# A change to a kernel

A Trainium2 kernel in raw Bass. Each change is traced through the code before it is run; then its result is given, and at the end why.

## The inputs

From the reference program:

~~~python
kernel_name = 'mk_adaln_ffn_d1_seqx_r8_ca1eb2'
~~~

The reference program's inputs, by name, type and shape:

~~~text
x: float32 [64, 32, 512]
cond_128: float32 [64, 128]
L0_cond_W0: float32 [128, 128]
L0_cond_b0: float32 [128]
L0_cond_W1: float32 [128, 128]
L0_cond_b1: float32 [128]
L0_cond_W2: float32 [128, 8]
L0_cond_b2: float32 [8]
L0_cond_weight: float32 [8, 32, 32, 1]
L0_cond_bias_k: float32 [8, 32]
L0_ffn_w_gate: float32 [256, 512]
L0_ffn_s_wgate: float32 [256]
L0_ffn_w_up: float32 [256, 512]
L0_ffn_s_wup: float32 [256]
L0_ffn_w_down: float32 [512, 256]
L0_ffn_s_wdown: float32 [512]
L0_ffn_inv_gate: float32 [512]
L0_ffn_inv_up: float32 [512]
L0_ffn_inv_inter: float32 [256]
~~~

## The kernel

This version passes the check below.

~~~python
from contextlib import ExitStack
import concourse.bass as bass
from concourse import mybir
ALU = mybir.AluOpType
ACT = mybir.ActivationFunctionType
AX_X = mybir.AxisListType.X
F32 = mybir.dt.float32
BF16 = mybir.dt.bfloat16
FP16 = mybir.dt.float16
U16 = mybir.dt.uint16
I32 = mybir.dt.int32
FP16_ONE = 0x3C00
BF16_ONE = 0x3F80
P = 128
QMAX = 127.0
SCALE_FLOOR = 1e-08
SWIGLU_LIMIT = 10.0
HALF_OFFSET = 1536.0
ROUND_MAGIC = 1.5 * 2.0**23 + float(0x6600)
LAG = dict(mix=-1, y=-1, xs=0, amax=2, scale=2, quant=2, turn=3, qT=3, gate_up=3, gate=4, silu=4, siluw=4, up=4,
           inter=4, xi=4, amax_i=5, scale_i=5, quant_i=5, turn_i=6, qiT=6, down=6, res=6)
SCALE_I_SLOT = LAG["scale_i"] - LAG["scale"]
def cond_columns(HID, B, K):
    at, where = 0, {}
    for name, n in (("emb", B), ("w0", HID), ("w1", HID), ("w2", K), ("b0", 1), ("b1", 1)):
        where[name] = (at, at + n)
        at += n
    return where, at
def top_half(ap):
    return ap.bitcast(BF16).rearrange("p (n two) -> p n two", two=2)[:, :, 1]
def low_fp16(ap):
    return ap.bitcast(FP16).rearrange("p (n two) -> p n two", two=2)[:, :, 0]
def adaln_ffn_kernel(nc: bass.Bass, x, cond_pack, b2, mix_stack, ident, w_gate_up, w_down, rows, out):
    ROWS, H = x.shape
    B, K = b2.shape
    C = ROWS // B
    G = P // C
    T = ROWS // P
    I = w_down.shape[0]
    HC, IC = H // P, I // P
    HID = P
    cols, cond_width = cond_columns(HID, B, K)
    WARM_COLUMNS = 512
    WGU_LOADS = 2
    PARTS = 3
    QUAD = 32
    STACK = PARTS * QUAD
    MIX_WIDTH = C * C + C
    MIX_CUTS = (0, MIX_WIDTH // 2, MIX_WIDTH)
    SLOTS = T + SCALE_I_SLOT
    DRAIN = T - 1 + LAG["quant"] + 1
    LAST = T - 1
    AHEAD = LAG["gate_up"]
    UP_HALVES = 2
    TWO_READERS = (0, LAST)
    FIRST_HALVES = (slice(0, H // 2), slice(H // 2, H))
    XS_BUFS, Y_BUFS, RES_BUFS, XI_BUFS = 4, 4, 4, 3
    x_tiles = x.rearrange("(t p) h -> t p h", p=P)
    out_tiles = out.rearrange("(t p) h -> t p h", p=P)
    with ExitStack() as ctx:
        def sb(name, shape, dt=F32):
            return ctx.enter_context(nc.sbuf_tensor(name, shape, dt))
        def sem(name):
            return ctx.enter_context(nc.semaphore(name))
        cond = sb("cond", [P, cond_width])
        b2_sb = sb("b2_sb", [B, K])
        mix = sb("mix", [STACK, MIX_WIDTH])
        eyes = sb("eyes", [P, 2 * P], U16)
        eye16 = eyes[:, 0:P].bitcast(FP16)
        eye_bf = eyes[0:B, P:P + B].bitcast(BF16)
        wgu = sb("wgu", [P, PARTS, HC, 2 * I])
        wd = sb("wd", [P, PARTS, IC, H])
        row_sb = sb("row_sb", list(rows.shape))
        swd = row_sb[:, 0:H]
        inv_gu = row_sb[:, H:3 * H].rearrange("p (n h) -> p n h", n=2)
        swg, swu, inv_i = (row_sb[:, 3 * H + n * I:3 * H + (n + 1) * I] for n in range(3))
        ones = sb("ones", [P, 1])
        h1 = sb("h1", [HID, B])
        h2 = sb("h2", [HID, B])
        logits = sb("logits", [B, K])
        neg_max = sb("neg_max", [B, 1])
        exps = sb("exps", [B, K])
        exp_sum = sb("exp_sum", [B, 1])
        exp_rsum = sb("exp_rsum", [B, 1])
        att = sb("att", [B, QUAD // K, K])
        attT = sb("attT", [STACK, G, QUAD], BF16)
        blocks = sb("blocks", [P, C + 1, QUAD])
        low_sum = sb("low_sum", [P, WGU_LOADS])
        split_flag = sb("split_flag", [1, 1], I32)
        low_out = sb("low_out", [P, HC * 2 * I // WGU_LOADS], BF16)
        warm = sb("warm", [1, 3])
        warm_in = sb("warm_in", [P, WARM_COLUMNS], BF16)
        x_sb = sb("x_sb", [P, T, H])
        y = sb("y", [P, Y_BUFS, H], BF16)
        xs = sb("xs", [P, XS_BUFS, 2, H])
        qT = sb("qT", [P, 2, 2 * HC, P], BF16)
        glu = sb("glu", [P, 2, I])
        inter = sb("inter", [P, 2, I], BF16)
        xi = sb("xi", [P, XI_BUFS, I])
        qiT = sb("qiT", [P, 2, IC, P], BF16)
        res = sb("res", [P, RES_BUFS, H])
        last_up = sb("last_up", [P, I])
        amax = sb("amax", [P, SLOTS, 3])
        scales = sb("scales", [P, SLOTS, 3, 4])
        rscales = sb("rscales", [P, SLOTS, 3, 4])
        def gu_scale(of, c, half):
            return of[:, c, 0, half:half + 1]
        def inter_scale(of, c):
            return of[:, c + SCALE_I_SLOT, 1, 0:1]
        bank = ctx.enter_context(nc.psum_tensor("bank", [P, 8, 512], F32))
        mix_ps = [bank[:, 0, :], bank[:, 1, :]]
        tr_ps = [bank[:, 2 + b, :].bitcast(FP16) for b in range(2)]
        gu_ps = [bank[:, 4, :], bank[:, 5, :]]
        up_ps = [bank[:, 4 + b, 0:I] for b in range(2)]
        tri_ps = bank[:, 6, :].bitcast(FP16)
        down_ps = bank[:, 7, :]
        first_ps = [bank[:, 2 * n, half] for n, half in enumerate(FIRST_HALVES)]
        agg_ps = [bank[:, 4, :], bank[:, 5, :], bank[:, 6, 0:C]]
        h_ps = [bank[:, 0, 0:B], bank[:, 1, 0:B]]
        logit_ps = bank[0:B, 2, 0:K]
        attT_ps = bank[0:STACK, 1, 128:128 + B // 2].bitcast(BF16)
        flag_ps = bank[0:1, 7, 0:1]
        warm_ps = bank[:, 3, :]
        cond_in = sem("cond_in")
        b2_in = sem("b2_in")
        mix_in = sem("mix_in")
        eye_in = sem("eye_in")
        wgu_in = [sem("wgu_first_in"), sem("wgu_second_in")]
        wd_in = sem("wd_in")
        swd_in = sem("swd_in")
        inv_in = sem("inv_in")
        glu_rows_in = sem("glu_rows_in")
        x_in = [sem(f"x_in_{t}") for t in range(T)]
        h_mm = sem("h_mm")
        h_act = sem("h_act")
        logit_mm = sem("logit_mm")
        softmax_step = sem("softmax_step")
        exp_done = sem("exp_done")
        mix_step = sem("mix_step")
        part_done = sem("part_done")
        attT_mm = sem("attT_mm")
        attT_done = sem("attT_done")
        agg_mm = sem("agg_mm")
        blocks_done = sem("blocks_done")
        attT_zeroed = sem("attT_zeroed")
        first_mixed = sem("first_mixed")
        first_y = sem("first_y")
        second_amax = sem("second_amax")
        gate_turned = sem("gate_turned")
        ones_done = sem("ones_done")
        att_zeroed = sem("att_zeroed")
        warm_set = sem("warm_set")
        amax_set = sem("amax_set")
        low_done = sem("low_done")
        flag_mm = sem("flag_mm")
        flag_done = sem("flag_done")
        wgu_split = sem("wgu_split")
        wd_scaled = sem("wd_scaled")
        wd_split_pool = sem("wd_split_pool")
        wd_split_dve = sem("wd_split_dve")
        out_stored = [sem(f"out_stored_{b}") for b in range(RES_BUFS)]
        mix_done = sem("mix_done")
        y_done = sem("y_done")
        xs_done = sem("xs_done")
        xs_gate_done = sem("xs_gate_done")
        xs_up_done = sem("xs_up_done")
        qT_up_done = sem("qT_up_done")
        amax_up_done = sem("amax_up_done")
        amax_done = sem("amax_done")
        scale_done = sem("scale_done")
        rscale_done = sem("rscale_done")
        qg_done = sem("qg_done")
        qu_done = sem("qu_done")
        tr_done = sem("tr_done")
        qT_done = sem("qT_done")
        gu_done = sem("gu_done")
        gate_done = sem("gate_done")
        silu_done = sem("silu_done")
        siluw_done = sem("siluw_done")
        up_done = sem("up_done")
        inter_done = sem("inter_done")
        xi_done = sem("xi_done")
        amax_i_done = sem("amax_i_done")
        qi_done = sem("qi_done")
        tri_done = sem("tri_done")
        qiT_done = sem("qiT_done")
        down_done = sem("down_done")
        res_done = sem("res_done")
        last_up_done = sem("last_up_done")
        last_product_done = sem("last_product_done")
        last_xi_done = sem("last_xi_done")
        last_down_done = sem("last_down_done")
        last_res_done = sem("last_res_done")
        last_stored = sem("last_stored")
        def wait_tile(eng, s, c):
            if c >= 0:
                eng.wait_ge(s, c + 1)
        def has(s, stage):
            return 0 <= s - LAG[stage] < T
        def rscales_ready(eng, slot):
            eng.wait_ge(rscale_done, slot + 1)
        def wgu_rows(n):
            return slice(n * HC // WGU_LOADS, (n + 1) * HC // WGU_LOADS)
        def turned(c, half):
            return tr_ps[(c + half) % 2 if c in TWO_READERS else c % 2][:, half * H:(half + 1) * H]
        LAST_HALVES = (slice(0, H // 2), slice(H // 2, H))
        def down_bank(c):
            return {LAST - 2: bank[:, 0, :], LAST - 1: bank[:, 1, :]}.get(c, down_ps)
        last_down_ps = [bank[:, 3, :], down_ps]
        def turned_inter(c):
            return (tr_ps[0] if c in (LAST - 2, LAST) else tri_ps)[:, 0:I]
        def less_top_half(rest, whole):
            return nc.vector.scalar_tensor_tensor(out=rest, in0=whole, scalar=1.0, in1=top_half(whole), op0=ALU.mult, op1=ALU.subtract)
        def weigh(product, value, weights):
            return nc.vector.scalar_tensor_tensor(out=product, in0=value, scalar=1.0, in1=weights, op0=ALU.mult, op1=ALU.mult)
        def split_wd(eng, part, i):
            whole = wd[:, part - 1, i, :]
            if eng is nc.vector:
                return less_top_half(wd[:, part, i, :], whole)
            return eng.tensor_tensor(wd[:, part, i, :], whole, top_half(whole), ALU.subtract)
        def bias_of(c):
            return blocks[:, C, c:c + 1]
        def low_halves(n):
            flat = wgu[:, 0, wgu_rows(n)].rearrange("p c n -> p (c n)").bitcast(U16)
            return flat.rearrange("p (n two) -> p n two", two=2)[:, :, 0]
        block = ctx.enter_context(nc.Block())
        @block.sync
        def _(sp):
            def load_x(t):
                sp.dma_start(x_sb[:, t, :], x_tiles[t]).then_inc(x_in[t], 16)
            def load_wgu(n):
                sp.dma_start(wgu[:, 0, wgu_rows(n)],
                             w_gate_up.rearrange("(c p) n -> p c n", p=P)[:, wgu_rows(n)]).then_inc(wgu_in[n], 16)
            sp.dma_start(cond[:], cond_pack).then_inc(cond_in, 16)
            sp.dma_start(wd[:, 0], w_down.rearrange("(c p) n -> p c n", p=P)).then_inc(wd_in, 16)
            sp.dma_start(row_sb[:, 0:H], rows[:, 0:H]).then_inc(swd_in, 16)
            load_wgu(0)
            load_x(0)
            load_wgu(1)
            sp.dma_start(row_sb[:, H:3 * H], rows[:, H:3 * H]).then_inc(inv_in, 16)
            load_x(1)
            load_x(2)
            load_x(3)
            sp.dma_start(row_sb[:, 3 * H:], rows[:, 3 * H:]).then_inc(glu_rows_in, 16)
            for t in range(4, T):
                load_x(t)
            for c in range(T - 1):
                wait_tile(sp, res_done, c)
                sp.dma_start(out_tiles[c], res[:, c % RES_BUFS, :]).then_inc(out_stored[c % RES_BUFS], 16)
            for n, half in enumerate(LAST_HALVES):
                sp.wait_ge(last_res_done, n + 1)
                sp.dma_start(out_tiles[T - 1][:, half], res[:, (T - 1) % RES_BUFS, half]).then_inc(last_stored, 16)
            for b in range(RES_BUFS):
                sp.wait_ge(out_stored[b], 16 * len(range(b, T - 1, RES_BUFS)))
            sp.wait_ge(last_stored, 16 * len(LAST_HALVES))
        @block.gpsimd
        def _(pool):
            nc.gpsimd.memset(ones[:], 1.0).then_inc(ones_done, 1)
            nc.gpsimd.memset(att[:], 0.0).then_inc(att_zeroed, 1)
            nc.gpsimd.memset(amax[:], 1.0).then_inc(amax_set, 1)
            nc.gpsimd.memset(attT[:], 0.0).then_inc(attT_zeroed, 1)
            pool.wait_ge(wd_in, 16)
            pool.wait_ge(swd_in, 16)
            pool.wait_ge(mix_step, 4)
            for i in range(IC):
                nc.gpsimd.tensor_tensor(wd[:, 0, i, :], wd[:, 0, i, :], swd, ALU.mult).then_inc(wd_scaled, 1)
            pool.wait_ge(inv_in, 16)
            def split_wd_again(i):
                pool.wait_ge(wd_split_dve, i + 1)
                split_wd(nc.gpsimd, 2, i).then_inc(wd_split_pool, 1)
            def split_wgu():
                pool.wait_ge(flag_done, 1)
                flag = pool.value_load(split_flag[0:1, 0:1], min_val=0, max_val=2**31 - 1)
                with pool.If(flag != 0):
                    for part in range(1, PARTS):
                        if part > 1:
                            pool.wait_ge(wgu_split, part - 1)
                        whole, rest = (wgu[:, n].rearrange("p c n -> p (c n)") for n in (part - 1, part))
                        nc.gpsimd.tensor_tensor(rest, whole, top_half(whole), ALU.subtract).then_inc(wgu_split, 1)
                pool.end_ifs()
            def weigh_silu(c):
                wait_tile(pool, silu_done, c)
                nc.gpsimd.tensor_tensor(glu[:, c % 2, :], glu[:, c % 2, :], swu, ALU.mult).then_inc(siluw_done, 1)
            def smooth_inter(c):
                wait_tile(pool, inter_done, c)
                wait_tile(pool, tri_done, c - XI_BUFS)
                nc.gpsimd.tensor_tensor(xi[:, c % XI_BUFS, :], inter[:, c % 2, :], inv_i, ALU.mult).then_inc(xi_done, 1)
            def weigh_half(c, half):
                return nc.gpsimd.tensor_tensor(xs[:, c % XS_BUFS, half], y[:, c % Y_BUFS, :], inv_gu[:, half], ALU.mult)
            wait_tile(pool, y_done, 0)
            cut = FIRST_HALVES[1]
            nc.gpsimd.tensor_tensor(xs[:, 0, 0, cut], y[:, 0, cut], inv_gu[:, 0, cut], ALU.mult).then_inc(xs_done, 1)
            for s in range(1, DRAIN):
                if has(s, "siluw"):
                    if s == LAG["siluw"]:
                        pool.wait_ge(glu_rows_in, 16)
                    weigh_silu(s - LAG["siluw"])
                if has(s, "xs"):
                    c = s - LAG["xs"]
                    wait_tile(pool, y_done, c)
                    wait_tile(pool, tr_done, c - XS_BUFS)
                    weigh_half(c, 0).then_inc(xs_gate_done, 1)
                if has(s, "xi"):
                    smooth_inter(s - LAG["xi"])
                if has(s, "xs"):
                    weigh_half(s - LAG["xs"], 1).then_inc(xs_done, 1)
                if s in (1, 2):
                    split_wd_again(s - 1)
                if s == 2:
                    split_wgu()
            weigh_silu(LAST - 1)
            smooth_inter(LAST - 1)
        @block.scalar
        def _(act):
            act.dma_start(mix[:], mix_stack).then_inc(mix_in, 16)
            act.dma_start(b2_sb[:], b2).then_inc(b2_in, 16)
            act.dma_start(eyes[:], ident).then_inc(eye_in, 16)
            act.wait_ge(ones_done, 1)
            nc.scalar.activation(warm[:, 0:1], ones[0:1, :], ACT.Gelu)
            for n, (h, bias) in enumerate(((h1, "b0"), (h2, "b1"))):
                act.wait_ge(h_mm, n + 1)
                nc.scalar.activation(h[:], h_ps[n], ACT.Gelu, bias=cond[:, cols[bias][0]:cols[bias][1]]).then_inc(h_act, 1)
            nc.scalar.activation(warm[:, 1:2], ones[0:1, :], ACT.Exp)
            act.wait_ge(softmax_step, 2)
            nc.scalar.activation(exps[:], logits[:], ACT.Exp, bias=neg_max[:], accum_out=exp_sum[:]).then_inc(exp_done, 1)
            nc.scalar.activation(warm[:, 2:3], ones[0:1, :], ACT.Silu)
            def sum_low_halves(n):
                act.wait_ge(wgu_in[n], 16)
                if n:
                    act.wait_ge(low_done, n)
                nc.scalar.activation(low_out[:], low_halves(n), ACT.Copy, accum_out=low_sum[:, n:n + 1]).then_inc(low_done, 1)
            def evict_y(c):
                wait_tile(act, mix_done, c)
                wait_tile(act, xs_done, c - Y_BUFS)
                wait_tile(act, xs_gate_done, c - Y_BUFS - 1)
                if c == Y_BUFS:
                    act.wait_ge(xs_up_done, 3)
                nc.scalar.activation(y[:, c % Y_BUFS, :], mix_ps[c % 2], ACT.Identity, bias=bias_of(c)).then_inc(y_done, 1)
            def quantise(c, half, done):
                nc.scalar.activation(xs[:, c % XS_BUFS, half, :], xs[:, c % XS_BUFS, half, :], ACT.Copy, bias=ROUND_MAGIC,
                                     scale=gu_scale(rscales, c, half)).then_inc(done, 1)
            for n in range(WGU_LOADS):
                sum_low_halves(n)
            act.wait_ge(blocks_done, 3)
            act.wait_ge(first_mixed, 1)
            nc.scalar.activation(y[:, 0, FIRST_HALVES[0]], first_ps[0], ACT.Identity, bias=bias_of(0)).then_inc(first_y, 1)
            wait_tile(act, mix_done, 0)
            nc.scalar.activation(y[:, 0, FIRST_HALVES[1]], first_ps[1], ACT.Identity, bias=bias_of(0)).then_inc(y_done, 1)
            evict_y(1)
            act.wait_ge(flag_mm, 1)
            nc.scalar.copy(split_flag[:].bitcast(F32), flag_ps).then_inc(flag_done, 1)
            evict_y(2)
            rscales_ready(act, 0)
            quantise(0, 0, qg_done)
            quantise(0, 1, qu_done)
            evict_y(3)
            def silu(c):
                wait_tile(act, gate_done, c)
                nc.scalar.activation(glu[:, c % 2, :], glu[:, c % 2, :], ACT.Silu).then_inc(silu_done, 1)
            def evict_qiT(c):
                wait_tile(act, tri_done, c)
                wait_tile(act, down_done, c - 2)
                nc.scalar.activation(qiT[:, c % 2].rearrange("p c n -> p (c n)"), turned_inter(c), ACT.Copy,
                                     bias=-HALF_OFFSET).then_inc(qiT_done, 1)
            def quantise_inter(c):
                rscales_ready(act, c + SCALE_I_SLOT)
                nc.scalar.activation(xi[:, c % XI_BUFS, :], xi[:, c % XI_BUFS, :], ACT.Copy, bias=ROUND_MAGIC,
                                     scale=inter_scale(rscales, c)).then_inc(qi_done, 1)
            for s in range(3, DRAIN):
                if has(s, "silu"):
                    silu(s - LAG["silu"])
                if has(s, "qiT"):
                    evict_qiT(s - LAG["qiT"])
                if has(s, "qT") and s > LAG["qT"]:
                    c = s - LAG["qT"]
                    wait_tile(act, tr_done, c)
                    wait_tile(act, gu_done, c - 2)
                    nc.scalar.activation(qT[:, c % 2].rearrange("p c n -> p (c n)"), tr_ps[c % 2], ACT.Copy,
                                         bias=-HALF_OFFSET).then_inc(qT_done, 1)
                if s == AHEAD + 1:
                    evict_y(s)
                elif has(s, "y") and s > AHEAD:
                    evict_y(s - LAG["y"])
                if has(s, "quant"):
                    c = s - LAG["quant"]
                    rscales_ready(act, c)
                    quantise(c, 0, qg_done)
                    quantise(c, 1, qu_done)
                if s == AHEAD + 1:
                    evict_y(s - LAG["y"])
                if has(s, "quant_i"):
                    quantise_inter(s - LAG["quant_i"])
            wait_tile(act, tr_done, LAST)
            wait_tile(act, gu_done, LAST - 2)
            nc.scalar.activation(qT[:, LAST % 2, 0:HC].rearrange("p c n -> p (c n)"), turned(LAST, 0), ACT.Copy,
                                 bias=-HALF_OFFSET).then_inc(qT_done, 1)
            silu(LAST - 1)
            evict_qiT(LAST - 3)
            quantise_inter(LAST - 2)
            evict_qiT(LAST - 2)
            silu(LAST)
            quantise_inter(LAST - 1)
            evict_qiT(LAST - 1)
            quantise_inter(LAST)
            evict_qiT(LAST)
        @block.vector
        def _(dve):
            def scale_slot(slot):
                if slot < T:
                    wait_tile(dve, amax_done, slot)
                if 0 <= slot - SCALE_I_SLOT < T:
                    wait_tile(dve, amax_i_done, slot - SCALE_I_SLOT)
                nc.vector.tensor_scalar(scales[:, slot, :, 0:2], amax[:, slot, :].unsqueeze(1).broadcast_to((P, 2, 3)),
                                        1.0 / QMAX, SCALE_FLOOR, ALU.mult, ALU.max).then_inc(scale_done, 1)
                dve.wait_ge(scale_done, slot + 1)
                nc.vector.reciprocal(rscales[:, slot, :, 0:2], scales[:, slot, :, 0:2]).then_inc(rscale_done, 1)
            def gate(c):
                wait_tile(dve, gu_done, c)
                nc.vector.scalar_tensor_tensor(out=glu[:, c % 2, :], in0=gu_ps[c % 2][:, 0:I], scalar=gu_scale(scales, c, 0),
                                               in1=swg, op0=ALU.mult, op1=ALU.mult).then_inc(gate_done, 1)
            def amax_inter(c, xi_ready):
                wait_tile(dve, xi_ready, c)
                nc.vector.tensor_reduce(amax[:, c + SCALE_I_SLOT, 2:3], xi[:, c % XI_BUFS, :], AX_X, ALU.max,
                                        apply_absolute_value=True).then_inc(amax_i_done, 1)
            def up(c):
                wait_tile(dve, siluw_done, c)
                nc.vector.scalar_tensor_tensor(out=up_ps[c % 2], in0=gu_ps[c % 2][:, I:2 * I], scalar=gu_scale(scales, c, 1),
                                               in1=glu[:, c % 2, :], op0=ALU.mult, op1=ALU.mult).then_inc(up_done, 1)
            def clip(c):
                wait_tile(dve, xi_done, c - 2)
                nc.vector.tensor_scalar(inter[:, c % 2, :], up_ps[c % 2], SWIGLU_LIMIT, -SWIGLU_LIMIT,
                                        ALU.min, ALU.max).then_inc(inter_done, 1)
            def add_x(c):
                wait_tile(dve, down_done, c)
                if c >= RES_BUFS:
                    dve.wait_ge(out_stored[c % RES_BUFS], 16 * (c // RES_BUFS))
                nc.vector.scalar_tensor_tensor(out=res[:, c % RES_BUFS, :], in0=down_bank(c), scalar=inter_scale(scales, c),
                                               in1=x_sb[:, c, :], op0=ALU.mult, op1=ALU.add).then_inc(res_done, 1)
            columns = warm_in[:].rearrange("p (n two) -> p n two", two=2)
            for n, value in enumerate((1.3671875, -0.7265625)):
                nc.vector.memset(columns[:, :, n], value).then_inc(warm_set, 1)
            def split_mix(rows, part):
                cut = mix[rows, MIX_CUTS[part]:MIX_CUTS[part + 1]]
                nc.vector.tensor_tensor(cut, cut, top_half(cut), ALU.subtract).then_inc(mix_step, 1)
            once, twice = slice(0, 2 * QUAD), slice(0, QUAD)
            dve.wait_ge(mix_in, 16)
            split_mix(once, 0)
            split_mix(once, 1)
            dve.wait_ge(logit_mm, 1)
            dve.wait_ge(b2_in, 16)
            nc.vector.tensor_tensor(logits[:], logit_ps, b2_sb[:], ALU.add).then_inc(softmax_step, 1)
            dve.wait_ge(softmax_step, 1)
            nc.vector.tensor_reduce(neg_max[:], logits[:], AX_X, ALU.max, negate=True).then_inc(softmax_step, 1)
            dve.wait_ge(mix_step, 1)
            split_mix(twice, 0)
            dve.wait_ge(exp_done, 1)
            dve.wait_ge(att_zeroed, 1)
            nc.vector.reciprocal(exp_rsum[:], exp_sum[:]).then_inc(softmax_step, 1)
            dve.wait_ge(softmax_step, 3)
            nc.vector.tensor_scalar(att[:, 0, :], exps[:], exp_rsum[:], None, ALU.mult).then_inc(part_done, 1)
            for part in range(1, PARTS):
                dve.wait_ge(part_done, part)
                less_top_half(att[:, part, :], att[:, part - 1, :]).then_inc(part_done, 1)
            dve.wait_ge(mix_step, 2)
            split_mix(twice, 1)
            dve.wait_ge(attT_mm, 1)
            dve.wait_ge(attT_zeroed, 1)
            nc.vector.tensor_copy(attT[:, :, 0:T], attT_ps.rearrange("p (t s) -> p s t", s=G)).then_inc(attT_done, 1)
            for n, outputs in enumerate((slice(0, C // 2), slice(C // 2, C), slice(C, C + 1))):
                dve.wait_ge(agg_mm, n + 1)
                nc.vector.transpose(blocks[:, outputs, :].rearrange("p o t -> p (o t)"), agg_ps[n]).then_inc(blocks_done, 1)
            dve.wait_ge(wd_scaled, IC)
            for i in range(IC):
                split_wd(nc.vector, 1, i).then_inc(wd_split_dve, 1)
            dve.wait_ge(inv_in, 16)
            dve.wait_ge(first_y, 1)
            for half in (1, 0):
                cut = FIRST_HALVES[0]
                weigh(xs[:, 0, half, cut], y[:, 0, cut], inv_gu[:, half, cut]).then_inc(xs_up_done, 1)
            wait_tile(dve, y_done, 0)
            cut = FIRST_HALVES[1]
            weigh(xs[:, 0, 1, cut], y[:, 0, cut], inv_gu[:, 1, cut]).then_inc(xs_up_done, 1)
            dve.wait_ge(amax_set, 1)
            dve.wait_ge(xs_up_done, 3)
            nc.vector.tensor_reduce(amax[:, 0, 1:2], xs[:, 0, 1, :], AX_X, ALU.max,
                                    apply_absolute_value=True).then_inc(amax_up_done, 1)
            wait_tile(dve, xs_done, 0)
            nc.vector.tensor_reduce(amax[:, 0, 0:1], xs[:, 0, 0, :], AX_X, ALU.max,
                                    apply_absolute_value=True).then_inc(amax_done, 1)
            dve.wait_ge(amax_up_done, 1)
            scale_slot(0)
            dve.wait_ge(xs_gate_done, 1)
            nc.vector.tensor_reduce(amax[:, 1, 0:1], xs[:, 1, 0, :], AX_X, ALU.max,
                                    apply_absolute_value=True).then_inc(second_amax, 1)
            wait_tile(dve, xs_done, 1)
            nc.vector.tensor_reduce(amax[:, 1, 1:2], xs[:, 1, 1, :], AX_X, ALU.max,
                                    apply_absolute_value=True).then_inc(amax_done, 1)
            dve.wait_ge(gate_turned, 1)
            nc.vector.tensor_scalar(qT[:, 0, 0:HC].rearrange("p c n -> p (c n)"), turned(0, 0), -HALF_OFFSET, None,
                                    ALU.add).then_inc(qT_done, 1)
            wait_tile(dve, tr_done, 0)
            nc.vector.tensor_scalar(qT[:, 0, HC:2 * HC].rearrange("p c n -> p (c n)"), turned(0, 1), -HALF_OFFSET, None,
                                    ALU.add).then_inc(qT_up_done, 1)
            dve.wait_ge(second_amax, 1)
            scale_slot(1)
            for s in range(LAG["gate"], DRAIN):
                if has(s, "gate"):
                    if s == LAG["gate"]:
                        dve.wait_ge(glu_rows_in, 16)
                    gate(s - LAG["gate"])
                if has(s, "amax"):
                    c = s - LAG["amax"]
                    wait_tile(dve, xs_done, c)
                    wait_tile(dve, xs_gate_done, c - 1)
                    nc.vector.tensor_reduce(amax[:, c, 0:2], xs[:, c % XS_BUFS], AX_X, ALU.max,
                                            apply_absolute_value=True).then_inc(amax_done, 1)
                if has(s, "amax_i"):
                    amax_inter(s - LAG["amax_i"], xi_done)
                scale_slot(s - LAG["scale"])
                if has(s, "up"):
                    up(s - LAG["up"])
                if has(s, "inter"):
                    wait_tile(dve, up_done, s - LAG["inter"])
                    clip(s - LAG["inter"])
                if has(s, "res"):
                    add_x(s - LAG["res"])
            gate(LAST - 1)
            wait_tile(dve, tr_done, LAST)
            nc.vector.tensor_scalar(qT[:, LAST % 2, HC:2 * HC].rearrange("p c n -> p (c n)"), turned(LAST, 1), -HALF_OFFSET, None,
                                    ALU.add).then_inc(qT_up_done, 1)
            amax_inter(LAST - 2, xi_done)
            scale_slot(LAST - 2 + SCALE_I_SLOT)
            up(LAST - 1)
            wait_tile(dve, up_done, LAST - 1)
            clip(LAST - 1)
            gate(LAST)
            nc.vector.scalar_tensor_tensor(out=last_up[:], in0=gu_ps[LAST % 2][:, I:2 * I], scalar=gu_scale(scales, LAST, 1),
                                           in1=swu, op0=ALU.mult, op1=ALU.mult).then_inc(last_up_done, 1)
            amax_inter(LAST - 1, xi_done)
            scale_slot(LAST - 1 + SCALE_I_SLOT)
            dve.wait_ge(last_up_done, 1)
            wait_tile(dve, silu_done, LAST)
            nc.vector.tensor_tensor(up_ps[LAST % 2], last_up[:], glu[:, LAST % 2, :], ALU.mult).then_inc(last_product_done, 1)
            dve.wait_ge(last_product_done, 1)
            clip(LAST)
            wait_tile(dve, inter_done, LAST)
            wait_tile(dve, tri_done, LAST - XI_BUFS)
            nc.vector.tensor_tensor(xi[:, LAST % XI_BUFS, :], inter[:, LAST % 2, :], inv_i, ALU.mult).then_inc(last_xi_done, LAST + 1)
            amax_inter(LAST, last_xi_done)
            scale_slot(LAST + SCALE_I_SLOT)
            for c in range(LAST - 3, LAST):
                add_x(c)
            b = (T - 1) % RES_BUFS
            dve.wait_ge(out_stored[b], 16 * ((T - 1) // RES_BUFS))
            for n, half in enumerate(LAST_HALVES):
                dve.wait_ge(last_down_done, n + 1)
                nc.vector.scalar_tensor_tensor(out=res[:, b, half], in0=last_down_ps[n][:, half], scalar=inter_scale(scales, T - 1),
                                               in1=x_sb[:, T - 1, half], op0=ALU.mult, op1=ALU.add).then_inc(last_res_done, 1)
        @block.tensor
        def _(pe):
            def part(name):
                return cond[:, cols[name][0]:cols[name][1]]
            def keep_warm(times, columns=WARM_COLUMNS, into=warm_ps):
                for _ in range(times):
                    nc.tensor.matmul(into[:, 0:columns], warm_in[:, 0:P], warm_in[:, 0:columns], start=True, stop=True)
            pe.wait_ge(warm_set, 2)
            keep_warm(4)
            pe.wait_ge(cond_in, 16)
            nc.tensor.matmul(h_ps[0], part("w0"), part("emb"), start=True, stop=True).then_inc(h_mm, 1)
            keep_warm(1, WARM_COLUMNS // 2)
            pe.wait_ge(h_act, 1)
            nc.tensor.matmul(h_ps[1], part("w1"), h1[:], start=True, stop=True).then_inc(h_mm, 1)
            keep_warm(1, WARM_COLUMNS // 2)
            pe.wait_ge(h_act, 2)
            nc.tensor.matmul(logit_ps, h2[:], part("w2"), start=True, stop=True).then_inc(logit_mm, 1)
            keep_warm(3)
            pe.wait_ge(exp_done, 1)
            keep_warm(1)
            pe.wait_ge(part_done, 1)
            keep_warm(1, WARM_COLUMNS // 2)
            pe.wait_ge(part_done, PARTS)
            pe.wait_ge(eye_in, 16)
            for n in range(PARTS):
                last = nc.tensor.transpose(attT_ps[n * QUAD:(n + 1) * QUAD, :], top_half(att[:].rearrange("b a k -> b (a k)")), eye_bf)
            last.then_inc(attT_mm, 1)
            keep_warm(1, WARM_COLUMNS // 2)
            pe.wait_ge(attT_done, 1)
            for n, product in enumerate(agg_ps):
                pe.wait_ge(mix_step, (PARTS, 4, 4)[n])
                at = n * (C // 2) * C
                nc.tensor.matmul(product, attT[:].rearrange("p s t -> p (s t)"), top_half(mix[:, at:at + product.shape[-1]]),
                                 start=True, stop=True).then_inc(agg_mm, 1)
            keep_warm(2, WARM_COLUMNS // 2)
            def mix_tile(c):
                if c == 0:
                    pe.wait_ge(blocks_done, 2)
                pe.wait_ge(x_in[c], 16)
                wait_tile(pe, y_done, c - 2)
                pieces = list(zip(first_ps, FIRST_HALVES, (first_mixed, mix_done))) if c == 0 else [(mix_ps[c % 2], slice(0, H), mix_done)]
                for mixed, cut, done in pieces:
                    for b in range(G):
                        quarter = slice(b * C, (b + 1) * C)
                        last = nc.tensor.matmul(mixed[quarter, :], blocks[quarter, 0:C, c], x_sb[quarter, c, cut],
                                                start=True, stop=True)
                    last.then_inc(done, 1)
            def turn_tile(c):
                wait_tile(pe, qT_done, c - 2)
                if c == 1:
                    pe.wait_ge(qT_up_done, 1)
                if c == LAST:
                    wait_tile(pe, qT_done, c - 1)
                for half, done in enumerate((qg_done, qu_done)):
                    wait_tile(pe, done, c)
                    rounded = low_fp16(xs[:, c % XS_BUFS, half, :])
                    for h in range(HC):
                        last = nc.tensor.transpose(turned(c, half)[:, h * P:(h + 1) * P], rounded[:, h * P:(h + 1) * P], eye16)
                    if c == 0 and half == 0:
                        last.then_inc(gate_turned, 1)
                last.then_inc(tr_done, 1)
            def turn_inter(c):
                wait_tile(pe, qi_done, c)
                wait_tile(pe, qiT_done, c - (1 if c < LAST - 2 else 2))
                rounded = low_fp16(xi[:, c % XI_BUFS, :])
                for i in range(IC):
                    last = nc.tensor.transpose(turned_inter(c)[:, i * P:(i + 1) * P], rounded[:, i * P:(i + 1) * P], eye16)
                last.then_inc(tri_done, 1)
            def down(c, between=None):
                wait_tile(pe, qiT_done, c)
                if c == 0:
                    pe.wait_ge(wd_split_pool, IC)
                    pe.wait_ge(wd_split_dve, IC)
                if c < LAST - 2:
                    wait_tile(pe, res_done, c - 1)
                else:
                    wait_tile(pe, y_done, LAST)
                    wait_tile(pe, qT_done, LAST)
                    pe.wait_ge(qT_up_done, UP_HALVES)
                for n in range(PARTS):
                    for i in range(IC):
                        if between and (n, i) == (PARTS - 1, IC - 1):
                            between()
                        last = nc.tensor.matmul(down_bank(c), qiT[:, c % 2, i, :], top_half(wd[:, n, i]),
                                                start=(n == 0 and i == 0), stop=(n == PARTS - 1 and i == IC - 1))
                last.then_inc(down_done, 1)
            def gate_up(c, parts):
                b = c % 2
                if c == 0:
                    for n in range(WGU_LOADS):
                        pe.wait_ge(wgu_in[n], 16)
                    if parts > 1:
                        pe.wait_ge(wgu_split, PARTS - 1)
                wait_tile(pe, qT_done, c)
                wait_tile(pe, inter_done, c - 2)
                for half in range(2):
                    if half == 1 and c in TWO_READERS:
                        pe.wait_ge(qT_up_done, UP_HALVES if c == LAST else 1)
                    for n in range(parts):
                        for h in range(HC):
                            last = nc.tensor.matmul(gu_ps[b][:, half * I:(half + 1) * I], qT[:, b, half * HC + h, :],
                                                    top_half(wgu[:, n, h])[:, half * I:(half + 1) * I],
                                                    start=(n == 0 and h == 0), stop=(n == parts - 1 and h == HC - 1))
                last.then_inc(gu_done, 1)
            def steps(parts):
                for s in range(AHEAD, DRAIN):
                    if s == AHEAD + 1:
                        mix_tile(s)
                    if has(s, "turn"):
                        turn_tile(s - LAG["turn"])
                    if has(s, "turn_i"):
                        turn_inter(s - LAG["turn_i"])
                    if has(s, "mix") and s > AHEAD:
                        mix_tile(s - LAG["mix"])
                    if has(s, "down"):
                        down(s - LAG["down"])
                    if has(s, "gate_up"):
                        gate_up(s - LAG["gate_up"], parts)
                turn_tile(LAST)
                turn_inter(LAST - 3)
                gate_up(LAST, parts)
                turn_inter(LAST - 2)
                down(LAST - 3)
                down(LAST - 2, lambda: turn_inter(LAST - 1))
                down(LAST - 1, lambda: turn_inter(LAST))
                wait_tile(pe, res_done, LAST - 3)
                wait_tile(pe, qiT_done, LAST)
                for m, cut in enumerate(LAST_HALVES):
                    for n in range(PARTS):
                        for i in range(IC):
                            last = nc.tensor.matmul(last_down_ps[m][:, cut], qiT[:, LAST % 2, i, :], top_half(wd[:, n, i])[:, cut],
                                                    start=(n == 0 and i == 0), stop=(n == PARTS - 1 and i == IC - 1))
                    last.then_inc(last_down_done, 1)
            mix_tile(0)
            mix_tile(1)
            pe.wait_ge(low_done, WGU_LOADS)
            pe.wait_ge(ones_done, 1)
            for n in range(WGU_LOADS):
                last = nc.tensor.matmul(flag_ps, low_sum[:, n:n + 1], ones[:], start=(n == 0), stop=(n == WGU_LOADS - 1))
            last.then_inc(flag_mm, 1)
            mix_tile(2)
            mix_tile(AHEAD)
            pe.wait_ge(flag_done, 1)
            flag = pe.value_load(split_flag[0:1, 0:1], min_val=0, max_val=2**31 - 1)
            with pe.If(flag == 0):
                steps(1)
            with pe.Else():
                steps(PARTS)
            pe.end_ifs()
def build(nc, arrays, out_shape):
    args = [nc.dram_tensor(name, a.shape, mybir.dt.from_np(a.dtype), kind="ExternalInput").ap()
            for name, a in arrays.items()]
    args.append(nc.dram_tensor("out", out_shape, F32, kind="ExternalOutput").ap())
    adaln_ffn_kernel(nc, *args)
def kernel(x, cond_128, L0_cond_W0, L0_cond_b0, L0_cond_W1, L0_cond_b1, L0_cond_W2, L0_cond_b2, L0_cond_weight,
           L0_cond_bias_k, L0_ffn_w_gate, L0_ffn_s_wgate, L0_ffn_w_up, L0_ffn_s_wup, L0_ffn_w_down, L0_ffn_s_wdown,
           L0_ffn_inv_gate, L0_ffn_inv_up, L0_ffn_inv_inter):
    import numpy as np
    import concourse.bacc as bacc
    from concourse.bass_utils import run_bass_kernel_spmd
    B, C, H = x.shape
    K = L0_cond_W2.shape[1]
    mix = np.concatenate([np.asarray(L0_cond_weight).reshape(K, C * C), np.asarray(L0_cond_bias_k)], axis=1)
    identities = np.zeros((P, 2 * P), np.uint16)
    identities[np.arange(P), np.arange(P)] = FP16_ONE
    identities[np.arange(P), P + np.arange(P)] = BF16_ONE
    arrays = {
        "x": np.asarray(x).reshape(B * C, H),
        "cond_pack": np.concatenate([np.asarray(cond_128).T, L0_cond_W0, L0_cond_W1, L0_cond_W2,
                                     np.asarray(L0_cond_b0)[:, None], np.asarray(L0_cond_b1)[:, None]], axis=1),
        "b2": np.tile(np.asarray(L0_cond_b2)[None, :], (B, 1)),
        "mix_stack": np.tile(mix, (96 // K, 1)),
        "ident": identities,
        "w_gate_up": np.concatenate([np.asarray(L0_ffn_w_gate).T, np.asarray(L0_ffn_w_up).T], axis=1),
        "w_down": np.asarray(L0_ffn_w_down).T,
        "rows": np.tile(np.concatenate([L0_ffn_s_wdown, L0_ffn_inv_gate, L0_ffn_inv_up, L0_ffn_s_wgate, L0_ffn_s_wup,
                                        L0_ffn_inv_inter])[None, :], (P, 1)),
    }
    arrays = {name: np.ascontiguousarray(a) for name, a in arrays.items()}
    nc = bacc.Bacc("TRN2", target_bir_lowering=False, num_devices=1)
    build(nc, arrays, (B * C, H))
    r = run_bass_kernel_spmd(nc, [arrays], core_ids=[0])
    return r.results[0]["out"].reshape(B, C, H)
~~~

## The check

Each version is built for the chip and then run in the instruction-level simulator with its race detector on. The run must end, and the outputs must be finite and agree with the reference within bounds. A version can fail by a data race, a semaphore race, a deadlock, NaN or inf, wrong values, a read of memory that it has not written, or a refusal by the build. The simulator fills memory that was never written with NaN and refuses most reads of bytes that still belong to an earlier tile. The race detector takes semaphore waits and drains, with what follows from them, as order. Queue order serves between TensorE's matmuls and transposes, except in the row-tile case below; on another engine it does not order a compute instruction's write after an earlier compute instruction's read, whatever the distance. It also counts as data races, when nothing orders them, two engines on one PSUM bank and 32-partition quadrant, reads included; two matmuls from different row tiles of one tiling mode into one bank and quadrant; and two Pool instructions in which different Q7 cores both read or both write the same 16 partitions, the cores being counted from each operand's start partition. A wait on an engine's compute instruction covers its earlier compute instructions. Most reads of SBUF or PSUM bytes last written under another tensor's name are refused, padding included.

## Change 1, to the kernel above

~~~diff
--- before.py
+++ after.py
@@ -51,6 +51,8 @@
     DRAIN = T - 1 + LAG["quant"] + 1
     LAST = T - 1
     AHEAD = LAG["gate_up"]
+    PAIRED = 2
+    PAIRS = (T - PAIRED) // 2
     UP_HALVES = 2
     TWO_READERS = (0, LAST)
     FIRST_HALVES = (slice(0, H // 2), slice(H // 2, H))
@@ -65,9 +67,9 @@
         cond = sb("cond", [P, cond_width])
         b2_sb = sb("b2_sb", [B, K])
         mix = sb("mix", [STACK, MIX_WIDTH])
-        eyes = sb("eyes", [P, 2 * P], U16)
+        eyes = sb("eyes", [P, ident.shape[1]], U16)
         eye16 = eyes[:, 0:P].bitcast(FP16)
-        eye_bf = eyes[0:B, P:P + B].bitcast(BF16)
+        places = eyes[0:B, P:2 * P].bitcast(BF16)
         wgu = sb("wgu", [P, PARTS, HC, 2 * I])
         wd = sb("wd", [P, PARTS, IC, H])
         row_sb = sb("row_sb", list(rows.shape))
@@ -83,8 +85,10 @@
         exp_sum = sb("exp_sum", [B, 1])
         exp_rsum = sb("exp_rsum", [B, 1])
         att = sb("att", [B, QUAD // K, K])
-        attT = sb("attT", [STACK, G, QUAD], BF16)
+        attT = sb("attT", [STACK, P], BF16)
         blocks = sb("blocks", [P, C + 1, QUAD])
+        turned_bias = sb("turned_bias", [P, PAIRS])
+        x_turned = sb("x_turned", [P, PAIRS, H])
         low_sum = sb("low_sum", [P, WGU_LOADS])
         split_flag = sb("split_flag", [1, 1], I32)
         low_out = sb("low_out", [P, HC * 2 * I // WGU_LOADS], BF16)
@@ -118,7 +122,7 @@
         agg_ps = [bank[:, 4, :], bank[:, 5, :], bank[:, 6, 0:C]]
         h_ps = [bank[:, 0, 0:B], bank[:, 1, 0:B]]
         logit_ps = bank[0:B, 2, 0:K]
-        attT_ps = bank[0:STACK, 1, 128:128 + B // 2].bitcast(BF16)
+        attT_ps = bank[0:STACK, 1, 128:128 + P]
         flag_ps = bank[0:1, 7, 0:1]
         warm_ps = bank[:, 3, :]
         cond_in = sem("cond_in")
@@ -142,7 +146,8 @@
         attT_done = sem("attT_done")
         agg_mm = sem("agg_mm")
         blocks_done = sem("blocks_done")
-        attT_zeroed = sem("attT_zeroed")
+        bias_turned = sem("bias_turned")
+        x_turned_in = [sem(f"x_turned_in_{n}") for n in range(PAIRS)]
         first_mixed = sem("first_mixed")
         first_y = sem("first_y")
         second_amax = sem("second_amax")
@@ -218,8 +223,13 @@
             if eng is nc.vector:
                 return less_top_half(wd[:, part, i, :], whole)
             return eng.tensor_tensor(wd[:, part, i, :], whole, top_half(whole), ALU.subtract)
+        def second(c):
+            return c >= PAIRED and c % 2 == 1
         def bias_of(c):
-            return blocks[:, C, c:c + 1]
+            n = (c - PAIRED) // 2
+            return turned_bias[:, n:n + 1] if second(c) else blocks[:, C, c:c + 1]
+        def quarter(m):
+            return slice(m * C, (m + 1) * C)
         def low_halves(n):
             flat = wgu[:, 0, wgu_rows(n)].rearrange("p c n -> p (c n)").bitcast(U16)
             return flat.rearrange("p (n two) -> p n two", two=2)[:, :, 0]
@@ -227,6 +237,13 @@
         @block.sync
         def _(sp):
             def load_x(t):
+                if second(t):
+                    n = (t - PAIRED) // 2
+                    sp.dma_start(x_turned[C:, n, :], x_tiles[t][:P - C]).then_inc(x_turned_in[n], 16)
+                    sp.dma_start(x_turned[:C, n, :], x_tiles[t][P - C:]).then_inc(x_turned_in[n], 16)
+                else:
+                    load_x_straight(t)
+            def load_x_straight(t):
                 sp.dma_start(x_sb[:, t, :], x_tiles[t]).then_inc(x_in[t], 16)
             def load_wgu(n):
                 sp.dma_start(wgu[:, 0, wgu_rows(n)],
@@ -244,6 +261,8 @@
             sp.dma_start(row_sb[:, 3 * H:], rows[:, 3 * H:]).then_inc(glu_rows_in, 16)
             for t in range(4, T):
                 load_x(t)
+            for t in range(PAIRED + 1, T, 2):
+                load_x_straight(t)
             for c in range(T - 1):
                 wait_tile(sp, res_done, c)
                 sp.dma_start(out_tiles[c], res[:, c % RES_BUFS, :]).then_inc(out_stored[c % RES_BUFS], 16)
@@ -258,7 +277,6 @@
             nc.gpsimd.memset(ones[:], 1.0).then_inc(ones_done, 1)
             nc.gpsimd.memset(att[:], 0.0).then_inc(att_zeroed, 1)
             nc.gpsimd.memset(amax[:], 1.0).then_inc(amax_set, 1)
-            nc.gpsimd.memset(attT[:], 0.0).then_inc(attT_zeroed, 1)
             pool.wait_ge(wd_in, 16)
             pool.wait_ge(swd_in, 16)
             pool.wait_ge(mix_step, 4)
@@ -333,6 +351,8 @@
                 wait_tile(act, mix_done, c)
                 wait_tile(act, xs_done, c - Y_BUFS)
                 wait_tile(act, xs_gate_done, c - Y_BUFS - 1)
+                if c == PAIRED + 1:
+                    act.wait_ge(bias_turned, G)
                 if c == Y_BUFS:
                     act.wait_ge(xs_up_done, 3)
                 nc.scalar.activation(y[:, c % Y_BUFS, :], mix_ps[c % 2], ACT.Identity, bias=bias_of(c)).then_inc(y_done, 1)
@@ -406,12 +426,16 @@
         @block.vector
         def _(dve):
             def scale_slot(slot):
+                scale_up(slot)
+                invert(slot)
+            def scale_up(slot):
                 if slot < T:
                     wait_tile(dve, amax_done, slot)
                 if 0 <= slot - SCALE_I_SLOT < T:
                     wait_tile(dve, amax_i_done, slot - SCALE_I_SLOT)
                 nc.vector.tensor_scalar(scales[:, slot, :, 0:2], amax[:, slot, :].unsqueeze(1).broadcast_to((P, 2, 3)),
                                         1.0 / QMAX, SCALE_FLOOR, ALU.mult, ALU.max).then_inc(scale_done, 1)
+            def invert(slot):
                 dve.wait_ge(scale_done, slot + 1)
                 nc.vector.reciprocal(rscales[:, slot, :, 0:2], scales[:, slot, :, 0:2]).then_inc(rscale_done, 1)
             def gate(c):
@@ -432,6 +456,8 @@
                                         ALU.min, ALU.max).then_inc(inter_done, 1)
             def add_x(c):
                 wait_tile(dve, down_done, c)
+                if second(c):
+                    dve.wait_ge(x_in[c], 16)
                 if c >= RES_BUFS:
                     dve.wait_ge(out_stored[c % RES_BUFS], 16 * (c // RES_BUFS))
                 nc.vector.scalar_tensor_tensor(out=res[:, c % RES_BUFS, :], in0=down_bank(c), scalar=inter_scale(scales, c),
@@ -464,11 +490,14 @@
             dve.wait_ge(mix_step, 2)
             split_mix(twice, 1)
             dve.wait_ge(attT_mm, 1)
-            dve.wait_ge(attT_zeroed, 1)
-            nc.vector.tensor_copy(attT[:, :, 0:T], attT_ps.rearrange("p (t s) -> p s t", s=G)).then_inc(attT_done, 1)
+            nc.vector.tensor_copy(attT[:], attT_ps).then_inc(attT_done, 1)
             for n, outputs in enumerate((slice(0, C // 2), slice(C // 2, C), slice(C, C + 1))):
                 dve.wait_ge(agg_mm, n + 1)
                 nc.vector.transpose(blocks[:, outputs, :].rearrange("p o t -> p (o t)"), agg_ps[n]).then_inc(blocks_done, 1)
+            dve.wait_ge(blocks_done, 3)
+            for m in range(G):
+                nc.vector.tensor_copy(turned_bias[quarter(m), :],
+                                      blocks[quarter((m + 1) % G), C, PAIRED + 1:T:2]).then_inc(bias_turned, 1)
             dve.wait_ge(wd_scaled, IC)
             for i in range(IC):
                 split_wd(nc.vector, 1, i).then_inc(wd_split_dve, 1)
@@ -516,12 +545,13 @@
                                             apply_absolute_value=True).then_inc(amax_done, 1)
                 if has(s, "amax_i"):
                     amax_inter(s - LAG["amax_i"], xi_done)
-                scale_slot(s - LAG["scale"])
                 if has(s, "up"):
                     up(s - LAG["up"])
+                scale_up(s - LAG["scale"])
                 if has(s, "inter"):
                     wait_tile(dve, up_done, s - LAG["inter"])
                     clip(s - LAG["inter"])
+                invert(s - LAG["scale"])
                 if has(s, "res"):
                     add_x(s - LAG["res"])
             gate(LAST - 1)
@@ -551,6 +581,7 @@
             for c in range(LAST - 3, LAST):
                 add_x(c)
             b = (T - 1) % RES_BUFS
+            dve.wait_ge(x_in[T - 1], 16)
             dve.wait_ge(out_stored[b], 16 * ((T - 1) // RES_BUFS))
             for n, half in enumerate(LAST_HALVES):
                 dve.wait_ge(last_down_done, n + 1)
@@ -581,14 +612,15 @@
             pe.wait_ge(part_done, PARTS)
             pe.wait_ge(eye_in, 16)
             for n in range(PARTS):
-                last = nc.tensor.transpose(attT_ps[n * QUAD:(n + 1) * QUAD, :], top_half(att[:].rearrange("b a k -> b (a k)")), eye_bf)
+                last = nc.tensor.matmul(attT_ps[n * QUAD:(n + 1) * QUAD, :], top_half(att[:].rearrange("b a k -> b (a k)")), places,
+                                        start=True, stop=True)
             last.then_inc(attT_mm, 1)
             keep_warm(1, WARM_COLUMNS // 2)
             pe.wait_ge(attT_done, 1)
             for n, product in enumerate(agg_ps):
                 pe.wait_ge(mix_step, (PARTS, 4, 4)[n])
                 at = n * (C // 2) * C
-                nc.tensor.matmul(product, attT[:].rearrange("p s t -> p (s t)"), top_half(mix[:, at:at + product.shape[-1]]),
+                nc.tensor.matmul(product, attT[:], top_half(mix[:, at:at + product.shape[-1]]),
                                  start=True, stop=True).then_inc(agg_mm, 1)
             keep_warm(2, WARM_COLUMNS // 2)
             def mix_tile(c):
@@ -598,11 +630,22 @@
                 wait_tile(pe, y_done, c - 2)
                 pieces = list(zip(first_ps, FIRST_HALVES, (first_mixed, mix_done))) if c == 0 else [(mix_ps[c % 2], slice(0, H), mix_done)]
                 for mixed, cut, done in pieces:
-                    for b in range(G):
-                        quarter = slice(b * C, (b + 1) * C)
-                        last = nc.tensor.matmul(mixed[quarter, :], blocks[quarter, 0:C, c], x_sb[quarter, c, cut],
+                    for m in range(G):
+                        last = nc.tensor.matmul(mixed[quarter(m), :], blocks[quarter(m), 0:C, c], x_sb[quarter(m), c, cut],
                                                 start=True, stop=True)
                     last.then_inc(done, 1)
+            def mix_pair(c):
+                n = (c - PAIRED) // 2
+                pe.wait_ge(x_in[c], 16)
+                pe.wait_ge(x_turned_in[n], 2 * 16)
+                wait_tile(pe, y_done, c - 1)
+                for m in range(G):
+                    nc.tensor.matmul(mix_ps[0][quarter(m), :], blocks[quarter(m), 0:C, c], x_sb[quarter(m), c, :],
+                                     start=True, stop=True)
+                    next_m = quarter((m + 1) % G)
+                    last = nc.tensor.matmul(mix_ps[1][quarter(m), :], blocks[next_m, 0:C, c + 1], x_turned[next_m, n, :],
+                                            start=True, stop=True)
+                last.then_inc(mix_done, 2)
             def turn_tile(c):
                 wait_tile(pe, qT_done, c - 2)
                 if c == 1:
@@ -663,13 +706,13 @@
             def steps(parts):
                 for s in range(AHEAD, DRAIN):
                     if s == AHEAD + 1:
-                        mix_tile(s)
+                        mix_pair(s)
                     if has(s, "turn"):
                         turn_tile(s - LAG["turn"])
                     if has(s, "turn_i"):
                         turn_inter(s - LAG["turn_i"])
-                    if has(s, "mix") and s > AHEAD:
-                        mix_tile(s - LAG["mix"])
+                    if has(s, "mix") and s > AHEAD + 1 and s % 2:
+                        mix_pair(s - LAG["mix"])
                     if has(s, "down"):
                         down(s - LAG["down"])
                     if has(s, "gate_up"):
@@ -696,8 +739,7 @@
             for n in range(WGU_LOADS):
                 last = nc.tensor.matmul(flag_ps, low_sum[:, n:n + 1], ones[:], start=(n == 0), stop=(n == WGU_LOADS - 1))
             last.then_inc(flag_mm, 1)
-            mix_tile(2)
-            mix_tile(AHEAD)
+            mix_pair(PAIRED)
             pe.wait_ge(flag_done, 1)
             flag = pe.value_load(split_flag[0:1, 0:1], min_val=0, max_val=2**31 - 1)
             with pe.If(flag == 0):
@@ -721,7 +763,10 @@
     mix = np.concatenate([np.asarray(L0_cond_weight).reshape(K, C * C), np.asarray(L0_cond_bias_k)], axis=1)
     identities = np.zeros((P, 2 * P), np.uint16)
     identities[np.arange(P), np.arange(P)] = FP16_ONE
-    identities[np.arange(P), P + np.arange(P)] = BF16_ONE
+    sample, per_tile, paired = np.arange(B), P // C, 2
+    tile, place = sample // per_tile, sample % per_tile
+    place = np.where((tile >= paired) & (tile % 2 == 1), (place + 1) % per_tile, place)
+    identities[sample, P + place * C + tile] = BF16_ONE
     arrays = {
         "x": np.asarray(x).reshape(B * C, H),
         "cond_pack": np.concatenate([np.asarray(cond_128).T, L0_cond_W0, L0_cond_W1, L0_cond_W2,
~~~

### Trace

**Step 1: the hunks.**
1. Constants `PAIRED = 2`, `PAIRS = (T - PAIRED) // 2`.
2. `eyes` keeps 2P columns; `eye_bf` becomes `places`, [B, 128].
3. `attT` becomes [96, 128]; `turned_bias` [P, PAIRS] and `x_turned` [P, PAIRS, H] are new.
4. `attT_ps` becomes fp32, bank 1 columns 128 to 255.
5. `attT_zeroed` goes with its memset and its wait; `bias_turned` and `x_turned_in[n]` come.
6. Helpers `second`, `bias_of`, `quarter`.
7. SP: odd tiles from 3 load rotated; straight copies come later.
8. ACT: `evict_y(3)` waits `bias_turned`.
9. DVE: `scale_slot` is split, its halves moved after `up` and `clip`; `x_in` waits added.
10. DVE: whole `attT` copy, four bias copies.
11. PE: placement matmul, `mix_pair`, new loop conditions.
12. Host: placement matrix.

**Step 2: shapes.** A full `mix_ps` bank is read into a row of `y`, so H = 512. `agg_ps` of 512 columns is C//2 outputs by 32, so C = 32 and G = 4. `gu_ps` holds 2I = 512, so I = 256. B = 4T, at most 128, so T is at most 32. The pairing needs T even. At T = 32, `x_turned` adds 30 KiB. The other large buffers are `x_sb` 64, `wgu` 24, `xs` 16, `wd` 12, `row_sb` 9 and `res` 8 KiB, plus roughly 30 KiB of smaller ones. That makes about 195 KiB against about 208 usable, and smaller T shrinks it quickly.

**Step 3: placement matmul.** `nc.tensor.matmul(attT_ps[n * QUAD:...], top_half(att...), places, start=True, stop=True)`: stationary [B, 32] bf16, moving [B, 128] bf16, output [32, 128] fp32 at partitions 0, 32, 64. The operands are legal. Each output column has at most one nonzero term, times 1.0, so the bf16 values survive exactly, and the fp32 to bf16 copy is exact too. Are unused columns undefined? They come out zero because `identities` starts as zeros, so the removed memset is not missed. No `attT_zeroed` wait remains.

**Step 4: bank 1 order.** `h_ps[1]` was read by ACT before `h_act` 2, on which PE waited. DVE's read of `attT_ps` ends at `attT_done`, on which PE waits before `mix_tile(1)` reuses bank 1. That wait also separates the placement matmuls from later ones on other row tiles.

**Step 5: where weights land.** Host column is `place * C + tile`. Sample 4t+s goes to place s, or to (s+1)%4 for odd t of 3 or more. The 32x32 transpose then puts it in `blocks[quarter(place), o, t]`. For tile 3, sample 0 sits in quarter 1 and sample 3 in quarter 0. `mix_pair` output quarter m uses `blocks[next_m, 0:C, c + 1]`, which is sample m's place. `x_turned[C:, n, :]` takes rows 0 to 95 and `x_turned[:C]` rows 96 to 127, so quarter m+1 holds sample m's rows and quarter 0 holds sample 3's. All agree. Output quarter m is back in natural order.

**Step 6: bias.** `turned_bias[quarter(m), :]` copies `blocks[quarter((m + 1) % G), C, PAIRED + 1:T:2]`: columns 3, 5, ..., T-1, which is PAIRS of them for even T. `bias_of(3)` gives n = 0, `bias_of(5)` n = 1. Is a copy between quadrants legal? It has one input, on 32 partitions starting at a multiple of 32; the Trainium skill's held-instruction rule for VectorE tracks input and output start quadrants separately, so they are independent. Its hang rule needs two SBUF inputs. DVE waits `blocks_done` 3 first; ACT waits `bias_turned` 4 before tile 3, the first reader of any column. This closes.

**Step 7: row tiles in mix_pair.** Bank 0 quadrant m is written from row tile m; bank 1 quadrant m from row tile m+1. Within a pair no quadrant of a bank has two row tiles. Across tiles, `mix_tile(1)` wrote bank 1 quadrant m from row tile m, then `mix_pair(2)` from m+1: a real change of row tile. `wait_tile(pe, y_done, c - 1)` asks y_done 2, which ACT gives only after reading tile 1, itself after `mix_done` 2. Ordered. Tile 0's piece in bank 0 is covered by the same wait. Off-diagonal tiles are allowed; the Trainium skill's tiling section composes row 32i with column 32j freely.

**Step 8: mix_done.** The last matmul adds 2. After tiles 0 and 1 it is 2, after pair (2,3) 4. `evict_y(2)` asks 3, `evict_y(3)` asks 4. That last matmul is later than all bank 0 ones, and matmuls complete in program order, so both banks are done.

**Step 9: pair schedule.** `mix_pair(2)`, then s=4 gives pair (4,5), s=5 pair (6,7), s=7 pair (8,9), and s=T-3 pair (T-2, T-1). Each tile comes once. Does the stricter y_done wait deadlock? At s=4 it needs `evict_y(3)`, which ACT issues before its loop. At s=5 it needs `evict_y(5)`, the end of ACT's step 4, needing pair (4,5), `xs_done` 2 and `quantise(2)`, nothing from PE step 5. For odd s of 7 or more it needs tile s, evicted in ACT step s-1 before `quantise(s-3)`, which `turn_tile(s-3)` already awaited. It does not hang.

**Step 10: loads.** `x_turned_in[n]` reaches 32 only from two full DMAs, and PE asks `2 * 16`. The halves are disjoint. Odd `x_sb` tiles from 3 are no longer awaited by PE; who orders DVE's read? `if second(c): dve.wait_ge(x_in[c], 16)` in `add_x`, and `dve.wait_ge(x_in[T - 1], 16)` at the tail. Even tiles still go through PE's wait and `down_done`. The straight loads precede SP's first wait, so they always issue.

**Step 11: DVE reorder.** Now `up(s-4)` comes before `scale_up(s-2)`. Does `siluw_done` depend on that scale? `up(0)` at s=4 needs Pool's `weigh_silu(0)`, before Pool's `xs(4)` and after its `xs(3)`, which needs y tile 3. ACT evicts tile 4 after `silu(0)` and the qT of tile 1 but before `quantise(2)`, the reader of slot 2. No cycle. At s=5, `silu(1)` opens ACT's step and needs only `gate(1)`; ACT's step 4 used slot 2, inverted in DVE's step 4. A middle step s likewise relies on slot s-3. `quantise_inter(s-6)` in ACT's step s-1 also uses slot s-3. Fine.

Data: `invert` waits `scale_done`, `clip` waits `up_done`, and `add_x(s-6)` reads slot s-3, awaited one step earlier. The tail calls `scale_slot` in the old order.

**Step 12: weighing.** Nothing open was found. The riskiest new access is bank 1 written from another row tile; `wait_tile(pe, y_done, c - 1)` closes it. What remains is T, which must be even. The forecast is a pass.

Verdict before the run: it passes the check (chance of passing: 88 in 100).

### Result

The version passed the check. It also gave the right result on a Trainium2 chip.

## Why change 1 passed

A near version failed with a data race:

~~~text
RaceCondition: Single-core race (core 0)
READ(blocks) without proper synchronization with prior op WRITE(blocks) which is DVE instruction #16, but this READ is only synchronized with DVE instructions through #13.
Prior Instruction I-608 : DVE StreamTranspose wait:S[agg_mm]>=3 out=[dt.float32@blocks_set+1024:[[1056, 128], [1, 32]]] in=[dt.float32@bank_set+3072:[[4096, 128], [1, 32]]]  update:S[blocks_done]++1
Current Instruction I-609 : DVE TensorCopy out=[dt.float32@turned_bias_set:[[7, 32], [1, 7]]] in=[dt.float32@blocks_set+34819:[[1056, 32], [2, 7]]]  update:S[bias_turned]++1
~~~

From that version to this one:

~~~diff
--- before.py
+++ after.py
@@ -495,4 +495,5 @@
                 dve.wait_ge(agg_mm, n + 1)
                 nc.vector.transpose(blocks[:, outputs, :].rearrange("p o t -> p (o t)"), agg_ps[n]).then_inc(blocks_done, 1)
+            dve.wait_ge(blocks_done, 3)
             for m in range(G):
                 nc.vector.tensor_copy(turned_bias[quarter(m), :],
~~~

The easiest break is inside hunk 13: DVE writes `blocks` with its third transpose and reads it back at once with four bias copies. `dve.wait_ge(blocks_done, 3)` keeps this right, since the third transpose's own increment makes the count 3.

The near version lacks only that line, and its message names the pair. I-608, the StreamTranspose at `blocks_set+1024`, incremented `blocks_done`; I-609, the TensorCopy into `turned_bias_set`, followed with no wait. The copy starts at 34819, which is 32 rows of 1056 plus 1024 plus 3: quarter 1, output row C, tile 3. That is the m = 0 copy, reading bytes that the third transpose has just written. The read was synchronised only through DVE instruction #13, while the writer is #16.

The rule comes from the message: adjacency on the DVE queue does not order this read after the write. The VectorE page agrees, stating that its DRAIN does not make a same-engine read-after-write safe and reporting stale reads on trn2. The near version on a chip: not run.

The reader on ACT has its own wait for `bias_turned` at G, which covers all four copies.

The trace in hindsight. The forecast was right. Step 6 decided it, with "DVE waits `blocks_done` 3 first", the very line whose absence raced. Step 12 ranked the bank 1 change of row tile as riskiest; step 7 closes that with y_done 2, and the near failure lay at step 6's line instead.

The open doubt over T is settled: the message's count of 7 columns from tile 3 in steps of 2 allows T of 16 or 17, and at 17 `mix_pair(16)` would index `x_turned_in[7]`, past its 7 entries, so T = 16. Then `x_turned` takes 14 KiB rather than step 2's bound of 30 KiB at T = 32. Step 2 kept to bounds.

To carry over. When a change adds a VectorE instruction that reads SBUF bytes written by the VectorE instruction just before it, look for a wait that covers the writer, or an explicit drain, between the two; queue adjacency is not enough.
